# A change to a kernel

A Trainium2 kernel in Tile for eight cores. Each change is traced through the code before it is run; then its result is given, and at the end why.

## The inputs

From the reference program:

~~~python
kernel_name = 'mk_cond_resid_d4_seqx_r4_a94a6c'
~~~

The reference program's inputs, by name, type and shape, before any split over the cores:

~~~text
x: bfloat16 [4, 512, 256]
cond_8: bfloat16 [4, 8]
L0_cond_skill_gate: bfloat16 [8, 256, 1024]
L0_cond_skill_up: bfloat16 [8, 256, 1024]
L0_cond_skill_down: bfloat16 [8, 1024, 256]
L0_cond_shared_gate: bfloat16 [256, 1024]
L0_cond_shared_up: bfloat16 [256, 1024]
L0_cond_shared_down: bfloat16 [1024, 256]
L1_cond_W_up: bfloat16 [8, 512, 256]
L1_cond_b_up: bfloat16 [8, 512]
L1_cond_W_gate: bfloat16 [8, 512, 256]
L1_cond_b_gate: bfloat16 [8, 512]
L1_cond_W_down: bfloat16 [8, 256, 512]
L1_cond_b_down: bfloat16 [8, 256]
L2_cond_weight: bfloat16 [8, 256, 256]
L2_cond_mask: bfloat16 [256, 256]
L2_cond_bias: bfloat16 [256]
L3_cond_W_base: bfloat16 [256, 256]
L3_cond_b_base: bfloat16 [256]
L3_cond_As: bfloat16 [8, 16, 256]
L3_cond_Bs: bfloat16 [8, 256, 16]
~~~

## The kernel

This version passes the check below.

~~~python
import concourse.bass as bass
import concourse.tile as tile
from concourse import mybir
from concourse.libnrt import PhysicalAddress, get_dma_mask_from_physical, logical_to_physical_core_id
from concourse.masks import make_identity
BF16 = mybir.dt.bfloat16
F32 = mybir.dt.float32
U32 = mybir.dt.uint32
ACT = mybir.ActivationFunctionType
ALU = mybir.AluOpType
ENG = mybir.EngineType
P = 128
def input_shard_spec():
    return {
        "x": (("core_a", "core_b"), "hbm", None),
        "cond_8": (("core_a", "core_b"), None),
    }
def kernel(tc, ins, outs):
    nc = tc.nc
    out = outs[0]
    x = ins["x"]
    cond = ins["cond_8"]
    out_rows = out[:, :, :].rearrange("b (h t p) d -> t p (b h) d", h=2, t=2, p=P)
    with (
        tc.tile_pool(name="const", bufs=1) as cp,
        tc.tile_pool(name="wts", bufs=1) as wp,
        tc.tile_pool(name="work", bufs=4) as kp,
        tc.tile_pool(name="psgu", bufs=4, space=bass.MemoryType.PSUM) as pgu,
        tc.tile_pool(name="psacc", bufs=1, space=bass.MemoryType.PSUM) as pacc,
        tc.tile_pool(name="psmisc", bufs=3, space=bass.MemoryType.PSUM) as pm,
    ):
        every = [cp.tile([P, 8, 256], BF16, name=f"every{t}") for t in range(2)]
        mine = [cp.tile([P, 256], BF16, name=f"mine{t}") for t in range(2)]
        ident = cp.tile([P, P], BF16, name="ident")
        warm = cp.tile([P, P], BF16, name="warm")
        nc.vector.memset(warm[:], 0.0)
        make_identity(nc, ident[:])
        with tc.manual_schedule(engines={ENG.PE, ENG.DVE, ENG.Activation, ENG.SP}):
            xs = cp.tile([P, 2, 256], BF16, name="xs")
            nc.sync.dma_start(out=xs[:], in_=x[0, :, :].rearrange("(t p) d -> p t d", p=P))
            cbc = cp.tile([P, 8], BF16, name="cbc")
            nc.scalar.dma_start(out=cbc[:], in_=cond[0:1, :].to_broadcast([P, 8]))
            cer = wp.tile([P, 1], BF16, name="cer")
            nc.scalar.dma_start(out=cer[:], in_=cond[0:1, :].rearrange("o (e u) -> e (o u)", u=1)[:, None, :].to_broadcast([8, 16, 1]))
            def view(src, e):
                if e is None:
                    return src[:, :].rearrange("(k p) i -> p k i", p=P)
                return src[bass.ds(e, 1), :, :].rearrange("e (k p) i -> p (e k) i", p=P)
            def load(dst, a):
                nc.sync.dma_start(out=dst, in_=a)
            W = []
            for m in range(3):
                W.append((wp.tile([P, 2, 1024], BF16, name=f"wg{m}"), wp.tile([P, 2, 1024], BF16, name=f"wu{m}"), wp.tile([P, 8, 256], BF16, name=f"wd{m}")))
            def load_mlp(m, e, srcs, lo, hi):
                g, u, d = W[m]
                sg, su, sd = srcs
                load(g[:, :, lo * P:hi * P], view(sg, e)[:, :, lo * P:hi * P])
                load(u[:, :, lo * P:hi * P], view(su, e)[:, :, lo * P:hi * P])
                load(d[:, lo:hi], view(sd, e)[:, lo:hi])
            shared = (ins["L0_cond_shared_gate"], ins["L0_cond_shared_up"], ins["L0_cond_shared_down"])
            skill = (ins["L0_cond_skill_gate"], ins["L0_cond_skill_up"], ins["L0_cond_skill_down"])
            for lo, hi in ((0, 2), (2, 5), (5, 8)):
                load_mlp(0, None, shared, lo, hi)
            dum = cp.tile([P, 2], F32, name="dum")
            nc.scalar.activation(out=dum[:], in_=warm[:, 0:2], func=ACT.Gelu_apprx_tanh)
            cf = cp.tile([P, 8], F32, name="cf")
            nc.vector.tensor_copy(out=cf[:], in_=cbc[:])
            top = cp.tile([P, 8], F32, name="top")
            idx = cp.tile([P, 8], U32, name="idx")
            nc.vector.max(out=top[:], in_=cf[:])
            nc.vector.max_index(out=idx[:], in_max=top[:], in_values=cf[:])
            wx = cp.tile([P, 2], F32, name="wx")
            dl = cp.tile([P, 2], F32, name="dl")
            nc.vector.tensor_tensor(out=dl[:, 0:1], in0=top[:, 0:1], in1=top[:, 1:2], op=ALU.subtract)
            nc.scalar.activation(out=dl[:, 1:2], in_=dl[:, 0:1], func=ACT.Tanh, scale=0.5)
            e1 = nc.sync.value_load(idx[0:1, 0:1], min_val=0, max_val=7)
            e2 = nc.sync.value_load(idx[0:1, 1:2], min_val=0, max_val=7)
            load_mlp(1, e1, skill, 0, 4)
            w2 = wp.tile([P, 8, 2, 256], BF16, name="w2")
            def load_w2(q):
                load(w2[:, 2 * q:2 * q + 2], ins["L2_cond_weight"][2 * q:2 * q + 2, :, :].rearrange("g (k p) t -> p g k t", p=P))
            load_w2(0)
            load_mlp(1, e1, skill, 4, 8)
            load_w2(1)
            wb = wp.tile([P, 2, 256], BF16, name="wb")
            load(wb[:], view(ins["L3_cond_W_base"], None))
            As = wp.tile([P, 256], BF16, name="As")
            load(As[:], ins["L3_cond_As"][:, :, :].rearrange("e r c -> (e r) c"))
            Bs = wp.tile([P, 2, 8, 16], BF16, name="Bs")
            for k in range(2):
                load(Bs[:, k], ins["L3_cond_Bs"][:, k * P:(k + 1) * P, :].rearrange("e p r -> p e r"))
            load_mlp(2, e2, skill, 0, 4)
            load_w2(2)
            load_w2(3)
            mk = wp.tile([P, 2, 256], BF16, name="mk")
            load(mk[:], view(ins["L2_cond_mask"], None))
            wup = wp.tile([P, 4, 256], BF16, name="wup")
            wgt = wp.tile([P, 4, 256], BF16, name="wgt")
            wdn = wp.tile([P, 2, 512], BF16, name="wdn")
            load(wup[:], view(ins["L1_cond_W_up"], e1))
            load_mlp(2, e2, skill, 4, 8)
            load(wgt[:], view(ins["L1_cond_W_gate"], e1))
            load(wdn[:], view(ins["L1_cond_W_down"], e1))
            brow = wp.tile([12, P], BF16, name="brow")
            load(brow[0:4, :], ins["L1_cond_b_up"][bass.ds(e1, 1), :].rearrange("e (k p) -> (e k) p", p=P))
            load(brow[4:8, :], ins["L1_cond_b_gate"][bass.ds(e1, 1), :].rearrange("e (k p) -> (e k) p", p=P))
            load(brow[8:10, :], ins["L1_cond_b_down"][bass.ds(e1, 1), :].rearrange("e (k p) -> (e k) p", p=P))
            load(brow[10:12, :], ins["L2_cond_bias"][:].rearrange("(k p) -> k p", p=P))
            b3 = wp.tile([P, 256], BF16, name="b3")
            load(b3[:], ins["L3_cond_b_base"][:].rearrange("(o d) -> o d", o=1).to_broadcast([P, 256]))
            for t in range(2):
                nc.gpsimd.memset(every[t][:], 0.0)
            pw0 = pgu.tile([P, 2, 2, P], F32, name="gu")
            def warm_up(n):
                for _ in range(n):
                    nc.tensor.matmul(pw0[:, 0, 0], lhsT=warm[:], rhs=warm[:], start=True, stop=True)
            warm_up(18)
            xT = cp.tile([P, 2, 256], BF16, name="xT")
            for k in range(2):
                pt = pm.tile([P, 256], BF16, name="pm")
                for t in range(2):
                    nc.tensor.transpose(pt[:, t * P:(t + 1) * P], xs[:, t, k * P:(k + 1) * P], ident[:])
                if k == 0:
                    nc.vector.tensor_copy(out=xT[:, k], in_=pt[:])
                else:
                    nc.scalar.activation(out=xT[:, k], in_=pt[:], func=ACT.Copy)
            warm_up(3)
            nc.vector.tensor_scalar(out=wx[:, 0:1], in0=dl[:, 1:2], scalar1=0.5, scalar2=0.5, op0=ALU.mult, op1=ALU.add)
            nc.vector.tensor_scalar(out=wx[:, 1:2], in0=dl[:, 1:2], scalar1=-0.5, scalar2=0.5, op0=ALU.mult, op1=ALU.add)
            c2 = cp.tile([P, 1], F32, name="c2")
            nc.vector.tensor_scalar(out=c2[:], in0=cer[:], scalar1=2.0, scalar2=None, op0=ALU.mult)
            acc = pacc.tile([P, 2, 256], F32, name="acc")
            wsc = [None, wx[:, 0:1], wx[:, 1:2]]
            tiles = [(m, i) for m in range(3) for i in range(8)]
            def gate_up(m, i):
                ps = pgu.tile([P, 2, 256], F32, name="gu")
                for j in range(2):
                    for k in range(2):
                        nc.tensor.matmul(ps[:, j], lhsT=W[m][j][:, k, i * P:(i + 1) * P], rhs=xT[:, k], start=(k == 0), stop=(k == 1))
                ge = kp.tile([P, 256], F32, name="ge")
                nc.scalar.activation(out=ge[:], in_=ps[:, 0], func=ACT.Gelu_apprx_tanh)
                hd = kp.tile([P, 256], BF16, name="hd")
                if m == 0:
                    nc.vector.tensor_tensor(out=hd[:], in0=ge[:], in1=ps[:, 1], op=ALU.mult)
                else:
                    nc.vector.scalar_tensor_tensor(out=hd[:], in0=ge[:], scalar=wsc[m], in1=ps[:, 1], op0=ALU.mult, op1=ALU.mult)
                return m, i, hd
            def down(m, i, hd):
                for k in range(2):
                    nc.tensor.matmul(acc[:, k], lhsT=W[m][2][:, i, k * P:(k + 1) * P], rhs=hd[:],
                                     start=(m, i, k) == (0, 0, 0), stop=(m, i, k) == (2, 7, 1), skip_group_check=True)
            wacc = cp.tile([P, 2, 256], F32, name="wacc")
            w2b = cp.tile([P, 2, 256], BF16, name="w2b")
            def wstep(g):
                if g == 0:
                    nc.vector.tensor_scalar(out=wacc[:], in0=w2[:, g], scalar1=cf[:, 0:1], scalar2=None, op0=ALU.mult)
                else:
                    nc.vector.scalar_tensor_tensor(out=wacc[:], in0=w2[:, g], scalar=cf[:, g:g + 1], in1=wacc[:], op0=ALU.mult, op1=ALU.add)
                if g == 7:
                    nc.vector.tensor_tensor(out=w2b[:], in0=wacc[:], in1=mk[:], op=ALU.mult)
            BsT = cp.tile([P, 256], BF16, name="BsT")
            P3 = cp.tile([P, 2, 256], BF16, name="P3")
            def p3_lora():
                pbs = pm.tile([P, 256], BF16, name="pm")
                for k in range(2):
                    nc.tensor.transpose(pbs[:, k * P:(k + 1) * P], Bs[:, k].rearrange("p e r -> p (e r)"), ident[:])
                nc.scalar.activation(out=BsT[:], in_=pbs[:], func=ACT.Copy, scale=c2[:])
            def p3_half(c):
                pp = pm.tile([P, 256], F32, name="pm")
                for o in range(2):
                    nc.tensor.matmul(pp[:, o * P:(o + 1) * P], lhsT=wb[:, o, c * P:(c + 1) * P], rhs=ident[:], start=(o == 0), stop=False, skip_group_check=True)
                nc.tensor.matmul(pp[:, c * P:(c + 1) * P], lhsT=ident[:], rhs=ident[:], start=False, stop=False, skip_group_check=True)
                nc.tensor.matmul(pp[:], lhsT=As[:, c * P:(c + 1) * P], rhs=BsT[:], start=False, stop=True, skip_group_check=True)
                nc.scalar.activation(out=P3[:, c], in_=pp[:], func=ACT.Copy)
            A = cp.tile([P, 2, 256], BF16, name="A")
            def a_half(t):
                pa = pm.tile([P, 256], F32, name="pm")
                for o in range(2):
                    nc.tensor.matmul(pa[:], lhsT=w2b[:, o, t * P:(t + 1) * P], rhs=P3[:, o], start=(o == 0), stop=(o == 1))
                nc.vector.tensor_tensor(out=A[:, t], in0=pa[:], in1=P3[:, t], op=ALU.add)
            WA = cp.tile([P, 4, 256], BF16, name="WA")
            wa_ps = {}
            def wa_quarter(h):
                if h % 2 == 0:
                    wa_ps[h // 2] = pm.tile([P, 2, 256], F32, name="pm")
                pw = wa_ps[h // 2]
                for k in range(2):
                    nc.tensor.matmul(pw[:, h % 2], lhsT=wdn[:, k, h * P:(h + 1) * P], rhs=A[:, k], start=(k == 0), stop=(k == 1))
                if h % 2 == 1:
                    nc.scalar.activation(out=WA[:, h - 1:h + 1], in_=pw[:], func=ACT.Copy)
            uT = cp.tile([P, 2, 512], BF16, name="uT")
            gT = cp.tile([P, 2, 512], BF16, name="gT")
            def flip(dst, src, k, on_act):
                pt = pm.tile([P, 512], BF16, name="pm")
                for h in range(4):
                    nc.tensor.transpose(pt[:, h * P:(h + 1) * P], src[:, h, k * P:(k + 1) * P], ident[:])
                if on_act:
                    nc.scalar.activation(out=dst[:, k], in_=pt[:], func=ACT.Copy)
                else:
                    nc.vector.tensor_copy(out=dst[:, k], in_=pt[:])
            bcol = cp.tile([P, 12], F32, name="bcol")
            bb16 = cp.tile([P, 4], BF16, name="bb16")
            bias = cp.tile([P, 256], F32, name="bias")
            def bias_cols():
                pb = pm.tile([P, 256], BF16, name="pm")
                nc.tensor.transpose(pb[:, 0:12], brow[:], ident[0:12, 0:12])
                nc.vector.tensor_copy(out=bcol[:], in_=pb[:, 0:12])
                nc.vector.tensor_copy(out=bb16[:], in_=bcol[:, 8:12])
            def bias_row():
                pbi = pm.tile([P, 256], F32, name="pm")
                for n, (c, m) in enumerate(((2, P3[:, 0]), (3, P3[:, 1]), (0, A[:, 0]), (1, A[:, 1]))):
                    nc.tensor.matmul(pbi[:], lhsT=bb16[:, c:c + 1].to_broadcast([P, P]), rhs=m, start=(n == 0), stop=(n == 3))
                nc.vector.tensor_tensor(out=bias[:], in0=pbi[:], in1=b3[:], op=ALU.add)
            side = {
                (1, 2): [lambda: wstep(0)], (1, 4): [lambda: wstep(1)], (1, 6): [lambda: wstep(2)],
                (2, 0): [lambda: wstep(3), p3_lora], (2, 1): [lambda: p3_half(0)], (2, 2): [lambda: wstep(4), lambda: p3_half(1)],
                (2, 3): [lambda: wstep(5)], (2, 4): [lambda: wstep(6), lambda: flip(uT, wup, 0, True)],
                (2, 5): [lambda: wstep(7), lambda: flip(uT, wup, 1, True)],
                (2, 6): [lambda: flip(gT, wgt, 0, True), lambda: a_half(0)],
                (2, 7): [lambda: a_half(1), lambda: flip(gT, wgt, 1, False)],
            }
            pend = []
            for tile_ in tiles:
                pend.append(gate_up(*tile_))
                for f in side.get(tile_, []):
                    f()
                if len(pend) > 2:
                    down(*pend.pop(0))
            bias_cols()
            wa_quarter(0)
            down(*pend.pop(0))
            wa_quarter(1)
            down(*pend.pop(0))
            x1 = cp.tile([P, 2, 2, P], BF16, name="x1")
            for t in range(2):
                nc.vector.tensor_tensor(out=x1[:, t], in0=acc[:, :, t * P:(t + 1) * P], in1=xT[:, :, t * P:(t + 1) * P], op=ALU.add)
            wa_quarter(2)
            wa_quarter(3)
            hid = [[None] * 4 for _ in range(2)]
            def up_gate(t):
                for h in range(4):
                    ps = pgu.tile([P, 2, P], F32, name="gu")
                    for j, ww in ((0, uT), (1, gT)):
                        for k in range(2):
                            nc.tensor.matmul(ps[:, j], lhsT=ww[:, k, h * P:(h + 1) * P], rhs=x1[:, t, k], start=(k == 0), stop=(k == 1))
                    si = kp.tile([P, P], F32, name="si")
                    nc.scalar.activation(out=si[:], in_=ps[:, 0], func=ACT.Silu, bias=bcol[:, h:h + 1])
                    hh = kp.tile([P, P], BF16, name="hh", bufs=8)
                    nc.vector.scalar_tensor_tensor(out=hh[:], in0=ps[:, 1], scalar=bcol[:, 4 + h:5 + h], in1=si[:], op0=ALU.add, op1=ALU.mult)
                    hid[t][h] = hh
            def final(t):
                po = pm.tile([P, 256], F32, name="pm")
                for k in range(2):
                    nc.tensor.matmul(po[:], lhsT=x1[:, t, k], rhs=A[:, k], start=(k == 0), stop=False)
                for h in range(4):
                    nc.tensor.matmul(po[:], lhsT=hid[t][h][:], rhs=WA[:, h], start=False, stop=(h == 3))
                nc.vector.tensor_tensor(out=mine[t][:], in0=po[:], in1=bias[:], op=ALU.add)
            up_gate(0)
            bias_row()
            up_gate(1)
            final(0)
            final(1)
        with tc.collective(replica_groups=[list(range(8))], shared_outs=[every[0][:], every[1][:]], sems=2) as cc:
            for arm in tc.SwitchCoreId([ENG.Pool], n=256):
                r = arm.logical % 8
                chip = [logical_to_physical_core_id(arm.logical - r + s, arm.node_id_4) for s in range(8)]
                root = PhysicalAddress.from_phys(chip[0], node_id=arm.node_id_4)
                masks = [get_dma_mask_from_physical(c, chip[0]) for c in chip]
                if r:
                    for t in range(2):
                        cc.remote_dma(every[t][:, r], mine[t][:], remote_sem=cc.sems[t], pid=root.pnc, routing_id=root.rid, dma_engine_mask=masks[r])
                else:
                    cc.wait_entry_barrier(synchronizes=[every[0][:], every[1][:]])
                    total = sum(m.bit_count() for m in masks[1:])
                    for t in range(2):
                        cc.wait_inc(cc.sems[t], total, acquire=[every[t][:]])
        for t in range(2):
            nc.sync.dma_start(out=out_rows[t][:, 0], in_=mine[t][:])
            nc.sync.dma_start(out=out_rows[t][:, 1:8], in_=every[t][:, 1:8])
~~~

## The check

Each version is built for the chip and then run in the instruction-level simulator with its race detector on. The run must end, and the outputs must be finite and agree with the reference within bounds. A version can fail by a data race, a semaphore race, a deadlock, NaN or inf, wrong values, a read of memory that it has not written, or a refusal by the build. The simulator fills memory that was never written with NaN and refuses most reads of bytes that still belong to an earlier tile. Tile gives a tile its slot at its first write; tiles of one tag take their slots in the order in which the code first writes them, while other ready work may be reordered; a deadlock over slots is found when the kernel is built. The race detector takes semaphore waits and drains, with what follows from them, as order. Queue order serves between TensorE's matmuls and transposes, except in the row-tile case below; on another engine it does not order a compute instruction's write after an earlier compute instruction's read, whatever the distance. It also counts as data races, when nothing orders them, two engines on one PSUM bank and 32-partition quadrant, reads included; two matmuls from different row tiles of one tiling mode into one bank and quadrant; and two Pool instructions in which different Q7 cores both read or both write the same 16 partitions, the cores being counted from each operand's start partition. A wait on an engine's compute instruction covers its earlier compute instructions. Most reads of SBUF or PSUM bytes last written under another tensor's name are refused, padding included.

## Change 1, to the kernel above

~~~diff
--- before.py
+++ after.py
@@ -79,27 +79,32 @@
             w2 = wp.tile([P, 8, 2, 256], BF16, name="w2")
             def load_w2(q):
                 load(w2[:, 2 * q:2 * q + 2], ins["L2_cond_weight"][2 * q:2 * q + 2, :, :].rearrange("g (k p) t -> p g k t", p=P))
+            def load_gu(m, e, srcs, lo, hi):
+                for j in range(2):
+                    load(W[m][j][:, :, lo * P:hi * P], view(srcs[j], e)[:, :, lo * P:hi * P])
             load_w2(0)
             load_mlp(1, e1, skill, 4, 8)
+            load_mlp(2, e2, skill, 0, 4)
             load_w2(1)
+            load_w2(2)
+            load_gu(2, e2, skill, 4, 6)
+            load_gu(2, e2, skill, 6, 8)
+            load(W[2][2][:, 4:8], view(skill[2], e2)[:, 4:8])
+            load_w2(3)
+            mk = wp.tile([P, 2, 256], BF16, name="mk")
+            load(mk[:], view(ins["L2_cond_mask"], None))
+            wup = wp.tile([P, 4, 256], BF16, name="wup")
+            load(wup[:], view(ins["L1_cond_W_up"], e1))
+            Bs = wp.tile([P, 2, 8, 16], BF16, name="Bs")
+            for k in range(2):
+                load(Bs[:, k], ins["L3_cond_Bs"][:, k * P:(k + 1) * P, :].rearrange("e p r -> p e r"))
             wb = wp.tile([P, 2, 256], BF16, name="wb")
             load(wb[:], view(ins["L3_cond_W_base"], None))
             As = wp.tile([P, 256], BF16, name="As")
             load(As[:], ins["L3_cond_As"][:, :, :].rearrange("e r c -> (e r) c"))
-            Bs = wp.tile([P, 2, 8, 16], BF16, name="Bs")
-            for k in range(2):
-                load(Bs[:, k], ins["L3_cond_Bs"][:, k * P:(k + 1) * P, :].rearrange("e p r -> p e r"))
-            load_mlp(2, e2, skill, 0, 4)
-            load_w2(2)
-            load_w2(3)
-            mk = wp.tile([P, 2, 256], BF16, name="mk")
-            load(mk[:], view(ins["L2_cond_mask"], None))
-            wup = wp.tile([P, 4, 256], BF16, name="wup")
             wgt = wp.tile([P, 4, 256], BF16, name="wgt")
+            load(wgt[:], view(ins["L1_cond_W_gate"], e1))
             wdn = wp.tile([P, 2, 512], BF16, name="wdn")
-            load(wup[:], view(ins["L1_cond_W_up"], e1))
-            load_mlp(2, e2, skill, 4, 8)
-            load(wgt[:], view(ins["L1_cond_W_gate"], e1))
             load(wdn[:], view(ins["L1_cond_W_down"], e1))
             brow = wp.tile([12, P], BF16, name="brow")
             load(brow[0:4, :], ins["L1_cond_b_up"][bass.ds(e1, 1), :].rearrange("e (k p) -> (e k) p", p=P))
@@ -150,14 +155,21 @@
                     nc.tensor.matmul(acc[:, k], lhsT=W[m][2][:, i, k * P:(k + 1) * P], rhs=hd[:],
                                      start=(m, i, k) == (0, 0, 0), stop=(m, i, k) == (2, 7, 1), skip_group_check=True)
             wacc = cp.tile([P, 2, 256], F32, name="wacc")
+            wacp = cp.tile([P, 2, 256], F32, name="wacp")
             w2b = cp.tile([P, 2, 256], BF16, name="w2b")
-            def wstep(g):
-                if g == 0:
-                    nc.vector.tensor_scalar(out=wacc[:], in0=w2[:, g], scalar1=cf[:, 0:1], scalar2=None, op0=ALU.mult)
-                else:
-                    nc.vector.scalar_tensor_tensor(out=wacc[:], in0=w2[:, g], scalar=cf[:, g:g + 1], in1=wacc[:], op0=ALU.mult, op1=ALU.add)
-                if g == 7:
-                    nc.vector.tensor_tensor(out=w2b[:], in0=wacc[:], in1=mk[:], op=ALU.mult)
+            def wstep(eng, dst, g, first):
+                if first:
+                    eng.tensor_scalar(out=dst[:], in0=w2[:, g], scalar1=cf[:, g:g + 1], scalar2=None, op0=ALU.mult)
+                else:
+                    eng.scalar_tensor_tensor(out=dst[:], in0=w2[:, g], scalar=cf[:, g:g + 1], in1=dst[:], op0=ALU.mult, op1=ALU.add)
+            def w_dve(g):
+                wstep(nc.vector, wacc, g, g == 0)
+            def w_pool(g):
+                wstep(nc.gpsimd, wacp, g, g == 2)
+            def w_merge():
+                nc.vector.tensor_tensor(out=wacc[:], in0=wacc[:], in1=wacp[:], op=ALU.add)
+            def w_mask():
+                nc.vector.tensor_tensor(out=w2b[:], in0=wacc[:], in1=mk[:], op=ALU.mult)
             BsT = cp.tile([P, 256], BF16, name="BsT")
             P3 = cp.tile([P, 2, 256], BF16, name="P3")
             def p3_lora():
@@ -190,14 +202,11 @@
                     nc.scalar.activation(out=WA[:, h - 1:h + 1], in_=pw[:], func=ACT.Copy)
             uT = cp.tile([P, 2, 512], BF16, name="uT")
             gT = cp.tile([P, 2, 512], BF16, name="gT")
-            def flip(dst, src, k, on_act):
+            def flip(dst, src, k):
                 pt = pm.tile([P, 512], BF16, name="pm")
                 for h in range(4):
                     nc.tensor.transpose(pt[:, h * P:(h + 1) * P], src[:, h, k * P:(k + 1) * P], ident[:])
-                if on_act:
-                    nc.scalar.activation(out=dst[:, k], in_=pt[:], func=ACT.Copy)
-                else:
-                    nc.vector.tensor_copy(out=dst[:, k], in_=pt[:])
+                nc.vector.tensor_copy(out=dst[:, k], in_=pt[:])
             bcol = cp.tile([P, 12], F32, name="bcol")
             bb16 = cp.tile([P, 4], BF16, name="bb16")
             bias = cp.tile([P, 256], F32, name="bias")
@@ -212,12 +221,9 @@
                     nc.tensor.matmul(pbi[:], lhsT=bb16[:, c:c + 1].to_broadcast([P, P]), rhs=m, start=(n == 0), stop=(n == 3))
                 nc.vector.tensor_tensor(out=bias[:], in0=pbi[:], in1=b3[:], op=ALU.add)
             side = {
-                (1, 2): [lambda: wstep(0)], (1, 4): [lambda: wstep(1)], (1, 6): [lambda: wstep(2)],
-                (2, 0): [lambda: wstep(3), p3_lora], (2, 1): [lambda: p3_half(0)], (2, 2): [lambda: wstep(4), lambda: p3_half(1)],
-                (2, 3): [lambda: wstep(5)], (2, 4): [lambda: wstep(6), lambda: flip(uT, wup, 0, True)],
-                (2, 5): [lambda: wstep(7), lambda: flip(uT, wup, 1, True)],
-                (2, 6): [lambda: flip(gT, wgt, 0, True), lambda: a_half(0)],
-                (2, 7): [lambda: a_half(1), lambda: flip(gT, wgt, 1, False)],
+                (1, 3): [lambda: w_dve(0)], (1, 5): [lambda: w_dve(1)], (1, 7): [lambda: w_pool(2), lambda: w_pool(3)],
+                (2, 1): [lambda: w_dve(4), lambda: w_pool(5)], (2, 4): [w_merge], (2, 5): [lambda: w_dve(6)], (2, 6): [lambda: w_dve(7)],
+                (2, 7): [lambda: flip(uT, wup, 0), lambda: flip(uT, wup, 1)],
             }
             pend = []
             for tile_ in tiles:
@@ -226,40 +232,46 @@
                     f()
                 if len(pend) > 2:
                     down(*pend.pop(0))
+            nc.scalar.activation(out=dum[:], in_=warm[:, 0:2], func=ACT.Silu)
+            down(*pend.pop(0))
+            w_mask()
+            p3_lora()
+            down(*pend.pop(0))
+            x1 = cp.tile([P, 2, 256], BF16, name="x1")
+            nc.vector.tensor_tensor(out=x1[:], in0=acc[:], in1=xT[:], op=ALU.add)
+            p3_half(0)
+            p3_half(1)
             bias_cols()
-            wa_quarter(0)
-            down(*pend.pop(0))
-            wa_quarter(1)
-            down(*pend.pop(0))
-            x1 = cp.tile([P, 2, 2, P], BF16, name="x1")
+            l1 = [[pgu.tile([P, 2, 256], F32, name="gu") for _ in range(2)] for _ in range(2)]
+            def proj(j, ww):
+                for h in range(4):
+                    for k in range(2):
+                        nc.tensor.matmul(l1[j][h // 2][:, h % 2], lhsT=ww[:, k, h * P:(h + 1) * P], rhs=x1[:, k], start=(k == 0), stop=(k == 1))
+            proj(0, uT)
+            si = []
+            for h in range(4):
+                si.append(kp.tile([P, 256], F32, name="si"))
+                nc.scalar.activation(out=si[h][:], in_=l1[0][h // 2][:, h % 2], func=ACT.Silu, bias=bcol[:, h:h + 1])
+            flip(gT, wgt, 0)
+            flip(gT, wgt, 1)
+            a_half(0)
+            a_half(1)
+            proj(1, gT)
+            hid = []
+            for h in range(4):
+                hid.append(kp.tile([P, 256], BF16, name="hh"))
+                nc.vector.scalar_tensor_tensor(out=hid[h][:], in0=l1[1][h // 2][:, h % 2], scalar=bcol[:, 4 + h:5 + h], in1=si[h][:], op0=ALU.add, op1=ALU.mult)
+            for h in range(4):
+                wa_quarter(h)
+            bias_row()
+            po = [pgu.tile([P, 256], F32, name="gu") for _ in range(2)]
             for t in range(2):
-                nc.vector.tensor_tensor(out=x1[:, t], in0=acc[:, :, t * P:(t + 1) * P], in1=xT[:, :, t * P:(t + 1) * P], op=ALU.add)
-            wa_quarter(2)
-            wa_quarter(3)
-            hid = [[None] * 4 for _ in range(2)]
-            def up_gate(t):
+                for k in range(2):
+                    nc.tensor.matmul(po[t][:], lhsT=x1[:, k, t * P:(t + 1) * P], rhs=A[:, k], start=(k == 0), stop=False)
+            for t in range(2):
                 for h in range(4):
-                    ps = pgu.tile([P, 2, P], F32, name="gu")
-                    for j, ww in ((0, uT), (1, gT)):
-                        for k in range(2):
-                            nc.tensor.matmul(ps[:, j], lhsT=ww[:, k, h * P:(h + 1) * P], rhs=x1[:, t, k], start=(k == 0), stop=(k == 1))
-                    si = kp.tile([P, P], F32, name="si")
-                    nc.scalar.activation(out=si[:], in_=ps[:, 0], func=ACT.Silu, bias=bcol[:, h:h + 1])
-                    hh = kp.tile([P, P], BF16, name="hh", bufs=8)
-                    nc.vector.scalar_tensor_tensor(out=hh[:], in0=ps[:, 1], scalar=bcol[:, 4 + h:5 + h], in1=si[:], op0=ALU.add, op1=ALU.mult)
-                    hid[t][h] = hh
-            def final(t):
-                po = pm.tile([P, 256], F32, name="pm")
-                for k in range(2):
-                    nc.tensor.matmul(po[:], lhsT=x1[:, t, k], rhs=A[:, k], start=(k == 0), stop=False)
-                for h in range(4):
-                    nc.tensor.matmul(po[:], lhsT=hid[t][h][:], rhs=WA[:, h], start=False, stop=(h == 3))
-                nc.vector.tensor_tensor(out=mine[t][:], in0=po[:], in1=bias[:], op=ALU.add)
-            up_gate(0)
-            bias_row()
-            up_gate(1)
-            final(0)
-            final(1)
+                    nc.tensor.matmul(po[t][:], lhsT=hid[h][:, t * P:(t + 1) * P], rhs=WA[:, h], start=False, stop=(h == 3))
+                nc.vector.tensor_tensor(out=mine[t][:], in0=po[t][:], in1=bias[:], op=ALU.add)
         with tc.collective(replica_groups=[list(range(8))], shared_outs=[every[0][:], every[1][:]], sems=2) as cc:
             for arm in tc.SwitchCoreId([ENG.Pool], n=256):
                 r = arm.logical % 8
~~~

### Trace

1. Hunks in the diff's order.
 - Loads: a new `load_gu`; the SP queue order of `w2`, `W[2]`, `mk`, `wup`, `Bs`, `wb`, `As`, `wgt`, `wdn` changes.
 - `wstep` is split into a DVE chain on `wacc` and a Pool chain on the new `wacp` ([P,2,256] F32), plus `w_merge` and `w_mask`.
 - `flip` always evacuates on DVE (tag "pm", 3 banks).
 - The `side` table is rewritten; `p3_lora`, `p3_half`, `a_half` and the `gT` flips leave the loop.
 - Tail: a Silu into `dum`, `x1` as [P,2,256], four `l1` and two `po` tiles in tag "gu" (4 banks), `si` and `hh` 256 wide with 4 slots each.

2. Load coverage. Does every byte of `W[2]` still arrive? `load_mlp(2, e2, skill, 0, 4)` fills gate and up columns 0:512 and down blocks 0:4. `load_gu(..., 4, 6)` fills 512:768 and `load_gu(..., 6, 8)` fills 768:1024, for j = 0 and 1, into `W[m][j]`, which are `wg` and `wu`. `load(W[2][2][:, 4:8], ...)` fills the remaining down blocks. `W[1]` keeps its two calls. `load_w2(0..3)` covers groups 0 to 7. `Bs`, `wb`, `As`, `mk`, `wup`, `wgt` and `wdn` each keep a complete load. `e1` and `e2` are read on SP before all of them. Nothing is left unwritten.

3. Eight-term sum. The DVE chain takes g = 0 at (1,3) with `first`, 1 at (1,5), 4 at (2,1). Pool takes 2 with `first` and 3 at (1,7), and 5 at (2,1). `w_merge` at (2,4) adds `wacp`, holding 2, 3, 5, to `wacc`, holding 0, 1, 4. DVE then adds 6 and 7 in (2,5) and (2,6). The total is 0 to 7, each once, with scalar `cf[:, g:g + 1]` each time; the first branch no longer fixes column 0, as it must not for g = 2. `w_mask` writes all of `w2b` before `a_half`. Only the order of fp32 additions changes.

4. Pool legality. May Pool run `eng.tensor_scalar` and `eng.scalar_tensor_tensor` here? Operands are `w2` (BF16, SBUF), `cf` (F32, SBUF) and `wacp` (F32, SBUF); none lies in PSUM, which is the access the Trainium skill's PSUM page forbids to GpSimd. Shapes agree: [P,2,256] against [P,2,256] with a [P,1] scalar. The Trainium skill does not say explicitly that Pool accepts `scalar_tensor_tensor`. No printed line makes it illegal, but this stays a residual risk of a build refusal.

5. Pool ordering. Does the in-place chain race across Q7 cores? The GPSIMD page of the Trainium skill warns that consecutive Pool instructions are no barrier between cores when one reads partitions that another core wrote. Here `dst`, `w2` and `cf` all start at partition 0 over 128 partitions, so core k touches only 16k to 16k+15 in every one. The write-read dependencies on `wacp` are also tracked by Tile. `w_merge` on DVE reads `wacp` after w_pool(5), a tracked cross-engine dependency. `wacp` is not rewritten afterwards.

6. Pool outside the manual set. `manual_schedule` lists PE, DVE, Activation and SP. Could Pool stall DVE for ever? w_pool(5) needs `w2` group 5 from SP, `cf` from an early DVE instruction, and its predecessor on `wacp`. SP's register loads depend only on `idx`, early on DVE. The collective's sends need `mine`, so they cannot complete ahead of this. No edge points back to `w_merge`.

7. Tag "pm", three slots. The order is two `xT` tiles, flip u0, flip u1, `pbs`, `pp`, `pp`, `pb`, flip g0, flip g1, `pa`, `pa`, two `wa_ps`, `pbi`. Each is evacuated directly after its matmuls, except that `wa_ps[0]` waits for quarter 1 and `wa_ps[1]` for quarter 3, neither of which needs a new slot. Flip g0 is the fourth tile after flip u1; its predecessors' readers (ACT on `pbs` and `pp`, DVE on `pb`) all precede it in code. Those readers need only loads and earlier results. No slot cycle.

8. Tag "gu", four slots. `l1` makes four tile() calls, but slots are taken at first write: `proj(0)` writes two, `proj(1)` two more. Their predecessors are the last gate/up tiles, whose readers were issued in the loop. `po[0]` and `po[1]` need freed slots. The two `l1[0]` tiles are released by the four `si` activations, and the `l1[1]` tiles by the four `hid` instructions, all issued before `po`. Since `proj(1)` itself never needs a fifth slot, PE does not wait on something behind itself. Two `po` tiles are then live together in different banks.

9. PSUM bits and banks. In `proj`, h = 0 starts on `l1[j][0][:,0]` at k = 0 and finishes at k = 1; h = 1 starts on `[:,1]` and clears the whole bank's bits, but the first group is finished and its data stay. h = 2 and 3 repeat this in the second tile. The zero-region rule in the Trainium skill's PSUM page therefore does no damage. `po[t]` starts only at k = 0 and stops at h = 3, one group per bank; opening both t groups first is safe because the banks differ. `acc` still has one start. Can ACT read `l1[0][0]` while PE writes that bank? Half 0's activation overlaps half 1's matmuls only if unordered; Tile serializes a same-bank pair of engines within a tensor.

10. Live SBUF tiles. `si` reaches four live tiles in four slots, and `hh` likewise; no fifth allocation exists. `hd` holds at most three pending tiles. `si` gains 2 KiB in total, `hh` stays at 8×256 = 4×512 bytes, and `wacp` adds 2 KiB; growth is small, so no space sum is needed.

11. Tail order and values. The loop leaves two pending tiles, and both `down` calls precede `x1 = acc + xT`, so (2,7,1) has stopped. `x1[:, k, t*P:(t+1)*P]` holds the same values as the old `x1[:, t, k]`. `bias_cols` precedes both uses of `bcol`. `p3_lora` precedes `p3_half`, and both P3 halves precede `a_half`. `A` precedes `wa_quarter`, `bias_row` and `po`; both gT flips precede `proj(1)`. `hid[h][:, t*P:...]` is [128,128] against `WA[:, h]`, giving the right 128 rows. Up still feeds Silu with columns 0:4, gate uses 4:8.

12. Other small items. The Silu into `dum` reads initialized `warm`; its overwrite of the earlier Gelu result is a tracked dependency, and `dum` is never read. DVE reads bf16 PSUM in `flip`, which is allowed at element alignment. `mine[t]` is fully written before the unchanged collective and output stores.

13. Forecast. No certain fault was met. The riskiest new access is Pool's in-place `wacp` chain and its DVE read in `w_merge`; `wstep(nc.gpsimd, wacp, g, g == 2)` initializes it first, every operand starts at partition 0, and Tile tracks the handover. The only notable residual is Pool's acceptance of `scalar_tensor_tensor`. A pass is expected.

Verdict before the run: it passes the check (chance of passing: 82 in 100).

### Result

The version was refused by the build.

~~~text
ValueError: I-443: Engine Pool is invalid for TensorScalarPtr instruction. Must be DVE. A scalar_tensor_tensor runs only on the Vector engine (DVE), and the compiler refuses the program. Use nc.vector.scalar_tensor_tensor
~~~

## Trying a fix

Step 4 left this open. `Engine Pool` comes from `w_pool(3)` and `w_pool(5)`, whose `first` is false, so `wstep` calls `eng.scalar_tensor_tensor` on `nc.gpsimd`. Pool needs that step as a scaled product and a separate add; this keeps its share of the sum there.

~~~diff
--- before.py
+++ after.py
@@ -157,4 +157,5 @@
             wacc = cp.tile([P, 2, 256], F32, name="wacc")
             wacp = cp.tile([P, 2, 256], F32, name="wacp")
+            wprod = cp.tile([P, 2, 256], F32, name="wprod")
             w2b = cp.tile([P, 2, 256], BF16, name="w2b")
             def wstep(eng, dst, g, first):
@@ -166,5 +167,7 @@
                 wstep(nc.vector, wacc, g, g == 0)
             def w_pool(g):
-                wstep(nc.gpsimd, wacp, g, g == 2)
+                wstep(nc.gpsimd, wacp if g == 2 else wprod, g, True)
+                if g != 2:
+                    nc.gpsimd.tensor_tensor(out=wacp[:], in0=wacp[:], in1=wprod[:], op=ALU.add)
             def w_merge():
                 nc.vector.tensor_tensor(out=wacc[:], in0=wacc[:], in1=wacp[:], op=ALU.add)
~~~

Pool now issues only `tensor_scalar` and `tensor_tensor`, all SBUF operands starting at partition 0. `wprod` costs 2 KiB per partition, and Tile tracks its reuse between groups 3 and 5. The sum stays complete. The main risk is that the message's TensorScalarPtr also covers a `tensor_scalar` with `cf` as pointer scalar, though its text names only `scalar_tensor_tensor`. A hidden tail fault is less likely. Chance of passing: 82 in 100.

The patched version passed the check.

The run confirms that the patch cures the fault: the build accepts Pool's `tensor_scalar` with `cf` as pointer scalar and its `tensor_tensor` adds. It was not run on a chip. Pool keeps groups 2, 3 and 5, but 3 and 5 now take two instructions each and share `wprod`. The forecast's "Pool now issues only `tensor_scalar` and `tensor_tensor`" holds for the sum alone: Pool still issues the `memset` of `every[t]`.

## Why change 1 failed

The rule that decides the case comes from the build's message: a `scalar_tensor_tensor` is for the Vector engine alone, whatever its two operations. Before the change nothing could break it, because `wstep` took no engine and called `nc.vector` throughout, and every other `scalar_tensor_tensor` in the kernel is on `nc.vector` too. A separate product and add on Pool falls outside the rule, and the run bears this out.

On a chip. The build refuses this version, so no program exists and nothing reaches a chip.

The trace in hindsight. Step 4 went wrong. It stood at the right line, then let PSUM access and matching shapes carry the verdict: "No printed line makes it illegal". Acceptance by Pool was assumed. In the passing kernel every `scalar_tensor_tensor` is on `nc.vector`, and its only printed direct Pool compute is `nc.gpsimd.memset`, so the engine argument was the wholly new pairing. That pointed to the risk without proving it; the deciding rule appears in the message.

The same doubt was due for Pool's `tensor_scalar`, which the patched version keeps and the build accepts. Step 5's argument that every operand starts at partition 0 applies to the patched version as well, since `wprod` starts there too.

Step 10 holds: `si` goes from 512 to 1024 bytes a slot, which over four slots is 2 KiB per partition. Step 7's count is off: `pbs`, two `pp` and `pb` come between, so flip g0 is the fifth tile after flip u1, not the fourth; the absence of a slot cycle does not turn on it. Step 13 named the residual but expected a pass, and the verdict gave 82 in 100.

To carry over. When a change routes an existing helper to another engine through an engine argument, list each instruction kind that the helper can emit on each branch and confirm that the new engine takes it; here `scalar_tensor_tensor` is accepted on the Vector engine only.
